# A change to a kernel

A Trainium2 kernel in raw Bass for eight cores. Each change is traced through the code before it is run; then its result is given, and at the end why.

## The inputs

The reference program's inputs, by name, type and shape, before any split over the cores:

~~~text
L0_attn_hidden_states: float32 [8, 2048, 2048]
L0_attn_slope_rate: float32 [16, 1, 1]
L0_attn_w_qkv: float32 [6144, 2048]
L0_attn_w_gate: float32 [2048, 2048]
L0_attn_w_out: float32 [2048, 2048]
L0_attn_norm_w: float32 [2048]
L0_ffn_pweight: float32 [2048, 2048, 4]
L0_ffn_nweight: float32 [2048, 2048, 4]
L0_ffn_exps: float32 [4]
L0_ffn_bexps: float32 [4]
L0_ffn_mask_weight: float32 [4]
L0_ffn_scale: float32 [1]
L0_ffn_pbias: float32 [2048, 4]
L0_ffn_nbias: float32 [2048, 4]
L0_ffn_biasscale: float32 [1]
~~~

## The kernel

This version passes the check below.

~~~python
import contextlib
import numpy as np
import concourse.bass as bass
import concourse.mybir as mybir
from concourse.bass_utils import run_bass_kernel_spmd
F32 = mybir.dt.float32
BF16 = mybir.dt.bfloat16
I32 = mybir.dt.int32
AF = mybir.ActivationFunctionType
ALU = mybir.AluOpType
NCORES = 8
T = 2048
D = 2048
NH = 16
HD = 128
NTT = T // 128
NFC = D // 128
NTG = T // 512
NBITS = 4
NW = 5
NX = 5
NHEADG = NH * 16
NG = NFC * NTG
_CO = {}
_off = 0
for _name, _w in [("id", 128), ("rampq", 128), ("idx", 128), ("tri", 128), ("rampk", 1),
                  ("slope", NH), ("pb2", NH * NBITS), ("nb2", NH * NBITS), ("exps", NBITS),
                  ("mw", NBITS), ("bexps", NBITS), ("scale", 1), ("bscale", 1)]:
    _CO[_name] = (_off, _off + _w)
    _off += _w
CW = _off
def make_groups():
    groups = []
    for tg in range(NTG):
        groups += [("v", 0, 4 * tg + i) for i in range(4)]
        groups += [(kind, 0, tg) for kind in ("k", "q", "gate")]
    for h in range(1, NH):
        groups += [("k", h, tg) for tg in range(NTG)]
        if h % 4 == 0:
            groups += [("v", h, tt) for tt in range(NTT)]
        groups += [(kind, h, tg) for kind in ("q", "gate") for tg in range(NTG)]
    groups += [("F", 0, tg) for tg in range(NTG)]
    for fc in range(NFC):
        if fc + 1 < NFC:
            groups += [("F", fc + 1, tg) for tg in range(NTG)]
        groups += [("O", fc, tg) for tg in range(NTG)]
    return groups
GROUPS = make_groups()
INDEX = {g: G for G, g in enumerate(GROUPS)}
def make_slabs():
    slabs = []
    for kind, h, i in GROUPS:
        if i == 0:
            if kind != "v":
                slabs.append((kind, h, 0, INDEX[kind, h, NTG - 1]))
            elif h > 0:
                slabs += [("v", h, part, INDEX["v", h, NTT - 1]) for part in range(4)]
    return slabs
SLABS = make_slabs()
SLAB_OF = {slab[:3]: w for w, slab in enumerate(SLABS)}
BASE = [0 if h == 0 else INDEX["k", h, 0] for h in range(NH)]
def is_ffn(w):
    return SLABS[w][0] == "F"
def nth_in_slot(w):
    return sum(1 for v in range(w % NW, w + 1, NW) if is_ffn(v) == is_ffn(w))
def make_order():
    order = {G: [] for G in range(len(GROUPS))}
    for tt in range(2, NTT):
        order[INDEX["v", 0, tt] - 2].append(("x", tt, 0))
    place = []
    for h in range(NH):
        if h == 0:
            at = dict(k=(13, 27), kv=(15, 16, 28, 29), sc=(16, 17, 25, 29), o=(23, 24, 30, 31),
                      ss=(25, 26, 32, 33))
        elif h % 4 == 0:
            at = dict(k=(2, 4), kv=(10, 14, 18, 22), sc=(23, 24, 25, 26), o=(25, 26, 27, 28),
                      ss=(27, 28, 29, 30))
        else:
            at = dict(k=(2, 4), kv=(5, 6, 7, 8), sc=(7, 8, 9, 10), o=(9, 10, 11, 12),
                      ss=(11, 12, 13, 14))
        for rank, kind in enumerate(("k", "kv", "o", "sc", "ss")):
            for c, s in enumerate(at[kind]):
                place.append((BASE[h] + s, rank, h, c, kind))
    for G, _, h, c, kind in sorted(place):
        order[G].append((kind, h, c))
    pieces = []
    for h in range(1, NH):
        if h == 1:
            starts = (1, 4)
        elif h % 4 == 0:
            starts = (-4, -1, 2, 5, 8, 11, 14, 17)
        elif h in (2, 6, 9, 11, 14):
            starts = (-4, -1, 2, 5)
        else:
            starts = (-4, -1, 2)
        pieces += [BASE[h] + s for s in starts]
    for u, G in enumerate(pieces):
        order[G].append(("wt", u, 0))
        order[G + 1].append(("wt", u, 1))
        order[G + 2].append(("wc", u, 0))
        order[G + 3].append(("wc", u, 1))
    for g in range(NTG):
        order[NHEADG + 6].append(("rb", g, 0))
    return order, pieces
def build_program():
    nc = bass.Bass("TRN2", target_bir_lowering=False)
    def din(name, shape):
        return nc.dram_tensor(name, list(shape), F32, kind="ExternalInput").ap()
    x_ap = din("x", (T, D))
    xT_ap = din("xT", (D, T))
    wproj_ap = din("wproj", (NH, 3, 128, NFC * 128))
    wv_ap = din("wv", (NH // 4, 4, 128, NFC * 128))
    wout_ap = din("wout", (NFC, 128, NH * 128))
    pn_ap = din("pn", (NFC, 4, 128, 4096))
    consts_ap = din("consts", (128, CW))
    normw_ap = din("normw", (128, NH))
    outT_ap = nc.dram_tensor("outT", [D, T], F32, kind="ExternalOutput").ap()
    wffn_dram = nc.dram_tensor("wffn_scr", [NFC, 128, NFC * 128], BF16, kind="Internal").ap()
    es = contextlib.ExitStack()
    def sb(stack, name, shape, dtype):
        return stack.enter_context(nc.sbuf_tensor(name, list(shape), dtype))
    def ps(name):
        return es.enter_context(nc.psum_tensor(name, [128, 512], F32))
    pP = [ps(f"pP{i}") for i in range(3)]
    pKV = ps("pKV")
    pSC = ps("pSC")
    pO = ps("pO")
    pSS = ps("pSS")
    pX = [pO[:].bitcast(BF16), pSS[:].bitcast(BF16)]
    pRB = [pKV, pSC, pO, pKV]
    id_bf = sb(es, "id_bf", (128, 128), BF16)
    ones_w = sb(es, "ones_w", (128, 224), BF16)
    biasW = sb(es, "biasW", (128, NFC), F32)
    normw = sb(es, "normw_sb", (128, NH), F32)
    kdec = sb(es, "kdec", (128, NH), F32)
    bd = sb(es, "bd", (128, NH), F32)
    cpos = sb(es, "cpos", (128, NBITS), F32)
    xnT = sb(es, "xnT", (128, NFC * T), BF16)
    wsl = [sb(es, f"wsl{i}", (128, NFC * 128), BF16) for i in range(NW)]
    csb = sb(es, "csb", (128, CW), F32)
    nslope = sb(es, "nslope", (128, NH), F32)
    krel = sb(es, "krel", (128, NH), F32)
    sgm = sb(es, "sgm", (128, NBITS), F32)
    btmp = sb(es, "btmp", (128, NH * NBITS), F32)
    bcnt = sb(es, "bcnt", (128, NFC), F32)
    bacc = sb(es, "bacc", (128, NFC), F32)
    babs = sb(es, "babs", (128, NFC), F32)
    bsgn = sb(es, "bsgn", (128, NFC), F32)
    mv = sb(es, "mv", (128, NTT * 2), F32)
    y_c = sb(es, "y_c", (128, NTT), F32)
    r_c = sb(es, "r_c", (128, NTT), F32)
    t_c = sb(es, "t_c", (128, NTT), F32)
    esA = contextlib.ExitStack()
    sb(esA, "heads0to3", (128, 4 * T), BF16)
    xtile = [sb(esA, f"xtile{i}", (128, D), F32) for i in range(NX)]
    xntok = [sb(esA, f"xntok{i}", (128, D), BF16) for i in range(2)]
    esA.close()
    O_sb = sb(es, "O_sb", (128, NH * T), BF16)
    esH = contextlib.ExitStack()
    pnr = [sb(esH, f"pnr{i}", (128, 4096), BF16) for i in range(2)]
    wv0 = [pnr[i // 2][:, (i % 2) * 2048:(i % 2 + 1) * 2048] for i in range(4)]
    wst = [sb(esH, f"wst{i}", (128, 512), BF16) for i in range(2)]
    wacc = sb(esH, "wacc", (128, 512), F32)
    bns = wacc[:, 0:NTT * 24]
    k_td = sb(esH, "k_td", (128, T), BF16)
    k_dim = sb(esH, "k_dim", (128, T), BF16)
    q_dim = sb(esH, "q_dim", (128, T), BF16)
    gate = sb(esH, "gate", (128, T), BF16)
    kv_bf = sb(esH, "kv_bf", (128, T), BF16)
    qdec_all = sb(esH, "qdec_all", (128, NH * 128), BF16)
    mask_all = sb(esH, "mask_all", (128, NH * 128), BF16)
    sT = [sb(esH, f"sT{i}", (128, 512), BF16) for i in range(2)]
    kv_f = sb(esH, "kv_f", (128, 512), F32)
    sq = [sb(esH, f"sq{i}", (128, 512), BF16) for i in range(2)]
    esH.close()
    esD = contextlib.ExitStack()
    xT_fc = [sb(esD, f"xT_fc{i}", (128, T), F32) for i in range(2)]
    g_t = [sb(esD, f"g_t{i}", (128, 512), BF16) for i in range(2 * NTG)]
    sel_f = sb(esD, "sel_f", (128, 512), F32)
    rv = sb(esD, "rv", (128, 512), F32)
    ry = sb(esD, "ry", (128, 512), F32)
    rt = sb(esD, "rt", (128, 512), F32)
    rsq_rep = sb(esD, "rsq_rep", (128, T), F32)
    s1 = [sb(esD, f"s1_{i}", (128, 512), F32) for i in range(2)]
    outb = [sb(esD, f"outb{i}", (128, 512), F32) for i in range(4)]
    esD.close()
    def cc(name):
        a, b = _CO[name]
        return csb[:, a:b]
    semstack = contextlib.ExitStack()
    def sem(name):
        return semstack.enter_context(nc.semaphore(name))
    d_cst = sem("d_cst")
    d_nw = sem("d_nw")
    d_v0 = sem("d_v0")
    d_x = [sem(f"d_x{i}") for i in range(NX)]
    d_w = [sem(f"d_w{i}") for i in range(NW)]
    d_wf = [sem(f"d_wf{i}") for i in range(NW)]
    d_pn = [sem(f"d_pn{i}") for i in range(2)]
    d_kt = [sem(f"d_kt{i}") for i in range(2)]
    d_wst = [sem(f"d_wst{i}") for i in range(2)]
    d_xT = [sem(f"d_xT{i}") for i in range(2)]
    d_out = [sem(f"d_out{i}") for i in range(4)]
    pe_x = sem("pe_x")
    pe_proj = sem("pe_proj")
    pe_kv = sem("pe_kv")
    pe_sc = sem("pe_sc")
    pe_o = sem("pe_o")
    pe_ss = sem("pe_ss")
    pe_rb = sem("pe_rb")
    v_own = sem("v_own")
    v_id = sem("v_id")
    v_ramp = sem("v_ramp")
    v_clip = sem("v_clip")
    v_bias = sem("v_bias")
    v_mv = sem("v_mv")
    v_xn = sem("v_xn")
    v_tr = sem("v_tr")
    v_kv = sem("v_kv")
    v_kvb = sem("v_kvb")
    v_sT = sem("v_sT")
    v_q = sem("v_q")
    v_gate = sem("v_gate")
    v_og = sem("v_og")
    v_w = sem("v_w")
    v_ry = sem("v_ry")
    v_rsq = sem("v_rsq")
    v_mulr = sem("v_mulr")
    v_mulg = sem("v_mulg")
    v_fin = sem("v_fin")
    g_own = sem("g_own")
    g_rstd = sem("g_rstd")
    a_dec = sem("a_dec")
    a_sgm = sem("a_sgm")
    a_bias = sem("a_bias")
    a_xev = sem("a_xev")
    a_proj = sem("a_proj")
    a_sq = sem("a_sq")
    a_pn = sem("a_pn")
    a_rb = sem("a_rb")
    a_rt = sem("a_rt")
    order, pieces = make_order()
    def ones_at(g):
        return ones_w[:, 96 - 32 * g:224 - 32 * g]
    def wait_bank(e, G):
        kind, a, b = GROUPS[G]
        if kind == "gate":
            e.wait_ge(v_gate, 4 * a + b + 1)
        elif kind == "F":
            e.wait_ge(a_proj, NHEADG + 4 * a + b + 1)
        elif kind == "O":
            e.wait_ge(v_mulr, 4 * a + b + 1)
        else:
            e.wait_ge(a_proj, G + 1)
    def wait_slab(e, w):
        if is_ffn(w):
            e.wait_ge(d_wf[w % NW], 16 * nth_in_slot(w))
        else:
            e.wait_ge(d_w[w % NW], 16 * nth_in_slot(w))
    def tensor_program(e):
        def x_transposes(tt):
            e.wait_ge(v_xn, tt + 1)
            if tt > 0:
                e.wait_ge(a_xev, 2 * tt)
            for half in range(2):
                for s in range(8):
                    fc = half * 8 + s
                    i = e.transpose(pX[half][:, s * 128:(s + 1) * 128],
                                    xntok[tt % 2][:, fc * 128:(fc + 1) * 128], id_bf[:])
                i.then_inc(pe_x, 1)
        def attention(kind, h, c):
            vt = h * T
            if kind == "kv":
                e.wait_ge(v_tr, 2 * h + 1 + c // 2)
                if 4 * h + c > 0:
                    e.wait_ge(v_kv, 4 * h + c)
                for i in range(4):
                    j = 4 * c + i
                    r = e.matmul(pKV[:, i * 128:(i + 1) * 128], k_td[:, j * 128:(j + 1) * 128],
                                 O_sb[:, vt + j * 128:vt + (j + 1) * 128], start=True, stop=True)
                r.then_inc(pe_kv, 1)
            elif kind == "sc":
                if 4 * h + c > 0:
                    e.wait_ge(v_sT, 4 * h + c)
                for i in range(4):
                    j = 4 * c + i
                    r = e.matmul(pSC[:, i * 128:(i + 1) * 128], k_dim[:, j * 128:(j + 1) * 128],
                                 q_dim[:, j * 128:(j + 1) * 128], start=True, stop=True)
                r.then_inc(pe_sc, 1)
            elif kind == "o":
                e.wait_ge(v_q, 4 * h + c + 1)
                if h == 0 and c == 0:
                    e.wait_ge(a_xev, 2 * NTT)
                if h == 0 and c >= 2:
                    e.wait_ge(v_kvb, c + 1)
                if 4 * h + c > 0:
                    e.wait_ge(v_og, 4 * h + c)
                for i in range(4):
                    j = 4 * c + i
                    if j > 0:
                        e.matmul(pO[:, i * 128:(i + 1) * 128], kv_bf[:, (j - 1) * 128:j * 128],
                                 q_dim[:, j * 128:(j + 1) * 128], start=True, stop=False)
                    r = e.matmul(pO[:, i * 128:(i + 1) * 128],
                                 O_sb[:, vt + j * 128:vt + (j + 1) * 128],
                                 sT[c % 2][:, i * 128:(i + 1) * 128], start=(j == 0), stop=True)
                r.then_inc(pe_o, 1)
            else:
                e.wait_ge(a_sq, 4 * h + c + 1)
                e.matmul(pSS[:], ones_at(c), sq[c % 2][:], start=(h == 0 and c == 0),
                         stop=(h == NH - 1 and c == 3)).then_inc(pe_ss, 1)
        e.wait_ge(v_id, 1)
        x_transposes(0)
        x_transposes(1)
        for G, (kind, a, b) in enumerate(GROUPS):
            if kind == "v":
                if a == 0:
                    e.wait_ge(a_xev, 2 * (b + 1))
                    if b == 0:
                        e.wait_ge(d_v0, 64)
                    slabs = wv0
                else:
                    w = SLAB_OF["v", a, 0]
                    if b == 0:
                        for part in range(4):
                            wait_slab(e, w + part)
                    slabs = [wsl[(w + part) % NW] for part in range(4)]
            else:
                w = SLAB_OF[kind, a, 0]
                rhs = O_sb if kind == "O" else xnT
                if kind == "O" and a == 0 and b == 0:
                    e.wait_ge(v_og, 4 * NH)
                if b == 0:
                    wait_slab(e, w)
            if G >= 3:
                wait_bank(e, G - 3)
            for c in range(NFC):
                if kind == "v":
                    i = e.matmul(pP[G % 3][:], xnT[:, c * T + b * 128:c * T + (b + 1) * 128],
                                 slabs[c // 4][:, (c % 4) * 512:(c % 4 + 1) * 512],
                                 start=(c == 0), stop=(c == NFC - 1))
                else:
                    i = e.matmul(pP[G % 3][:], wsl[w % NW][:, c * 128:(c + 1) * 128],
                                 rhs[:, c * T + b * 512:c * T + (b + 1) * 512],
                                 start=(c == 0), stop=(c == NFC - 1))
            i.then_inc(pe_proj, 1)
            for kind, a, b in order[G]:
                if kind == "x":
                    x_transposes(a)
                elif kind in ("kv", "sc", "o", "ss"):
                    attention(kind, a, b)
                elif kind == "rb":
                    if a == 0:
                        e.wait_ge(v_rsq, 1)
                    if a == 3:
                        e.wait_ge(a_rb, 1)
                    e.matmul(pRB[a][:], sel_f[:, a * 128:(a + 1) * 128], rv[:],
                             start=True, stop=True).then_inc(pe_rb, 1)
    def vector_program(e):
        own = [0]
        def mark(i):
            own[0] += 1
            i.then_inc(v_own, 1)
        def settle():
            e.wait_ge(v_own, own[0])
        def token_stats(tt):
            e.wait_ge(d_x[tt % NX], 16 * (tt // NX + 1))
            for p in range(4):
                i = e.bn_stats(out=bns[:, tt * 24 + 6 * p:tt * 24 + 6 * p + 6],
                               in_=xtile[tt % NX][:, p * 512:(p + 1) * 512])
            mark(i)
            settle()
            e.bn_aggr(out=mv[:, 2 * tt:2 * tt + 2],
                      in_=bns[:, tt * 24:tt * 24 + 24]).then_inc(v_mv, 1)
        def token_norm(tt):
            e.wait_ge(g_rstd, tt + 1)
            if tt >= 2:
                e.wait_ge(pe_x, 2 * (tt - 1))
            e.tensor_scalar(out=xntok[tt % 2][:], in0=xtile[tt % NX][:],
                            scalar1=mv[:, 2 * tt:2 * tt + 1], scalar2=r_c[:, tt:tt + 1],
                            op0=ALU.subtract, op1=ALU.mult).then_inc(v_xn, 1)
        def attention(kind, h, c):
            n = 4 * h + c
            if kind == "k":
                e.wait_ge(d_kt[c], 16 * (h + 1))
                half = k_td[:, c * 1024:(c + 1) * 1024]
                e.tensor_scalar_mul(out=half, in0=half,
                                    scalar1=kdec[:, h:h + 1]).then_inc(v_tr, 1)
            elif kind == "kv":
                e.wait_ge(pe_kv, n + 1)
                if n > 0:
                    e.wait_ge(v_kvb, n)
                last = 3 if c < 3 else 2
                for i in range(last + 1):
                    if c == 0 and i == 0:
                        r = e.tensor_copy(out=kv_f[:, 0:128], in_=pKV[:, 0:128])
                    else:
                        p = (i + 3) % 4
                        if i > 0:
                            settle()
                        r = e.scalar_tensor_tensor(out=kv_f[:, i * 128:(i + 1) * 128],
                                                   in0=kv_f[:, p * 128:(p + 1) * 128],
                                                   scalar=bd[:, h:h + 1],
                                                   in1=pKV[:, i * 128:(i + 1) * 128],
                                                   op0=ALU.mult, op1=ALU.add)
                    if i < last:
                        mark(r)
                r.then_inc(v_kv, 1)
                e.wait_ge(v_kv, n + 1)
                w = (last + 1) * 128
                e.tensor_copy(out=kv_bf[:, c * 512:c * 512 + w], in_=kv_f[:, 0:w]).then_inc(v_kvb, 1)
            elif kind == "sc":
                e.wait_ge(pe_sc, n + 1)
                e.tensor_tensor(out=sT[c % 2][:].rearrange("p (j m) -> p j m", m=128),
                                in0=pSC[:].rearrange("p (j m) -> p j m", m=128),
                                in1=mask_all[:, h * 128:(h + 1) * 128].unsqueeze(1).broadcast_to(
                                    [128, 4, 128]), op=ALU.mult).then_inc(v_sT, 1)
                qv = q_dim[:, c * 512:(c + 1) * 512].rearrange("p (j m) -> p j m", m=128)
                e.tensor_tensor(out=qv, in0=qv,
                                in1=qdec_all[:, h * 128:(h + 1) * 128].unsqueeze(1).broadcast_to(
                                    [128, 4, 128]), op=ALU.mult).then_inc(v_q, 1)
            elif kind == "o":
                e.wait_ge(a_sq, n + 1)
                e.wait_ge(v_gate, n + 1)
                e.scalar_tensor_tensor(out=O_sb[:, h * T + c * 512:h * T + (c + 1) * 512], in0=pO[:],
                                       scalar=normw[:, h:h + 1], in1=gate[:, c * 512:(c + 1) * 512],
                                       op0=ALU.mult, op1=ALU.mult).then_inc(v_og, 1)
        def weight_piece(u, part):
            b = u % 2
            if part == 0:
                e.wait_ge(a_pn, 2 * u + 2)
                mark(e.tensor_sub(out=pnr[b][:, 0:2048], in0=pnr[b][:, 0:2048],
                                  in1=pnr[b][:, 2048:4096]))
                settle()
                mark(e.tensor_scalar_mul(out=wacc[:], in0=pnr[b][:, 0:512], scalar1=cpos[:, 0:1]))
                settle()
                mark(e.scalar_tensor_tensor(out=wacc[:], in0=pnr[b][:, 512:1024], scalar=cpos[:, 1:2],
                                            in1=wacc[:], op0=ALU.mult, op1=ALU.add))
                return
            settle()
            mark(e.scalar_tensor_tensor(out=wacc[:], in0=pnr[b][:, 1024:1536], scalar=cpos[:, 2:3],
                                        in1=wacc[:], op0=ALU.mult, op1=ALU.add))
            settle()
            if u >= 2:
                e.wait_ge(d_wst[b], 16 * (u // 2))
            e.scalar_tensor_tensor(out=wst[b][:], in0=pnr[b][:, 1536:2048], scalar=cpos[:, 3:4],
                                   in1=wacc[:], op0=ALU.mult, op1=ALU.add).then_inc(v_w, 1)
        def bias_counts():
            e.wait_ge(a_bias, 2)
            mark(e.tensor_single_scalar(out=bcnt[:], in_=babs[:], scalar=0.5, op=ALU.is_ge))
            for k in range(1, 15):
                settle()
                mark(e.scalar_tensor_tensor(out=bcnt[:], in0=babs[:], scalar=k + 0.5, in1=bcnt[:],
                                            op0=ALU.is_ge, op1=ALU.add))
            settle()
            mark(e.tensor_mul(out=bcnt[:], in0=bcnt[:], in1=bsgn[:]))
            settle()
            e.tensor_scalar(out=biasW[:], in0=bcnt[:], scalar1=1.0 / 15.0, scalar2=cc("bscale"),
                            op0=ALU.mult, op1=ALU.mult).then_inc(v_bias, 1)
        def piece_factors():
            e.wait_ge(a_sgm, 1)
            mark(e.tensor_scalar(out=sgm[:], in0=sgm[:], scalar1=0.5, scalar2=0.5,
                                 op0=ALU.mult, op1=ALU.add))
            settle()
            mark(e.tensor_mul(out=cpos[:], in0=sgm[:], in1=cc("exps")))
            settle()
            mark(e.tensor_scalar(out=cpos[:], in0=cpos[:], scalar1=cc("scale"), scalar2=0.5,
                                 op0=ALU.mult, op1=ALU.mult))
        def cut_masks(h0, h1):
            e.wait_ge(a_dec, 1)
            mv3 = mask_all[:, h0 * 128:h1 * 128].rearrange("p (h m) -> p h m", m=128)
            mark(e.tensor_tensor(out=mv3, in0=mv3, in1=cc("tri").unsqueeze(1).broadcast_to(
                [128, h1 - h0, 128]), op=ALU.mult))
        e.wait_ge(d_cst, 16)
        e.tensor_scalar_mul(out=krel[:], in0=cc("slope"), scalar1=cc("rampk"))
        e.tensor_scalar_mul(out=nslope[:], in0=cc("slope"), scalar1=-1.0).then_inc(v_ramp, 1)
        e.tensor_copy(out=id_bf[:], in_=cc("id")).then_inc(v_id, 1)
        mark(e.memset(ones_w[:], 0.0))
        settle()
        e.memset(ones_w[:, 96:128], 1.0)
        mark(e.tensor_sub(out=btmp[:], in0=cc("pb2"), in1=cc("nb2")))
        btr = btmp[:].rearrange("p (g n) -> p n g", n=NBITS)
        bx = cc("bexps")
        settle()
        mark(e.tensor_scalar_mul(out=bacc[:], in0=btr[:, 0, :], scalar1=bx[:, 0:1]))
        for n in range(1, NBITS):
            settle()
            mark(e.scalar_tensor_tensor(out=bacc[:], in0=btr[:, n, :], scalar=bx[:, n:n + 1],
                                        in1=bacc[:], op0=ALU.mult, op1=ALU.add))
        settle()
        e.tensor_scalar(out=bacc[:], in0=bacc[:], scalar1=1.0, scalar2=-1.0,
                        op0=ALU.min, op1=ALU.max).then_inc(v_clip, 1)
        token_stats(0)
        for tt in range(4):
            token_stats(tt + 1)
            token_norm(tt)
        for G, (group, ga, gb) in enumerate(GROUPS):
            for kind, tt, _ in order[G]:
                if kind == "x":
                    if tt + 3 < NTT:
                        token_stats(tt + 3)
                    if tt + 2 < NTT:
                        token_norm(tt + 2)
            if G == 14:
                cut_masks(0, 1)
            if G == 22:
                e.wait_ge(d_nw, 16)
            if G == 27:
                cut_masks(1, NH)
                piece_factors()
            if G == BASE[4] + 6:
                bias_counts()
            if group == "O":
                fc, tg = ga, gb
                gi = 4 * fc + tg
                par, ob = gi % 2, gi % 4
                e.wait_ge(pe_proj, G + 1)
                if fc == 0:
                    e.wait_ge(a_rb, tg + 1)
                e.tensor_tensor(out=s1[par][:], in0=pP[G % 3][:],
                                in1=rsq_rep[:, tg * 512:(tg + 1) * 512],
                                op=ALU.mult).then_inc(v_mulr, 1)
                e.wait_ge(v_mulr, gi + 1)
                e.wait_ge(a_proj, NHEADG + gi + 1)
                e.tensor_tensor(out=s1[par][:], in0=s1[par][:], in1=g_t[gi % 8][:],
                                op=ALU.mult).then_inc(v_mulg, 1)
                e.wait_ge(v_mulg, gi + 1)
                if tg == 0:
                    e.wait_ge(d_xT[fc % 2], 16 * (fc // 2 + 1))
                if gi >= 4:
                    e.wait_ge(d_out[ob], 16 * (gi // 4))
                e.tensor_tensor(out=outb[ob][:], in0=s1[par][:],
                                in1=xT_fc[fc % 2][:, tg * 512:(tg + 1) * 512],
                                op=ALU.add).then_inc(v_fin, 1)
            for kind, a, b in order[G]:
                if kind in ("k", "kv", "sc", "o"):
                    attention(kind, a, b)
                elif kind == "ss" and a == NH - 1 and b == 3:
                    e.wait_ge(pe_ss, 4 * NH)
                    e.wait_ge(pe_o, 4 * NH)
                    mark(e.memset(sel_f[:], 0.0))
                    settle()
                    for g in range(NTG):
                        e.memset(sel_f[32 * g:32 * g + 1, g * 128:(g + 1) * 128], 1.0)
                    e.tensor_scalar(out=ry[:], in0=pSS[:], scalar1=1.0 / D, scalar2=1e-6,
                                    op0=ALU.mult, op1=ALU.add).then_inc(v_ry, 1)
                    e.wait_ge(a_rt, 1)
                    mark(e.reciprocal(out=rv[:], in_=rt[:]))
                    settle()
                    mark(e.tensor_mul(out=rt[:], in0=rv[:], in1=rv[:]))
                    settle()
                    mark(e.tensor_mul(out=rt[:], in0=rt[:], in1=ry[:]))
                    settle()
                    mark(e.tensor_scalar(out=rt[:], in0=rt[:], scalar1=-0.5, scalar2=1.5,
                                         op0=ALU.mult, op1=ALU.add))
                    settle()
                    e.tensor_mul(out=rv[:], in0=rv[:], in1=rt[:]).then_inc(v_rsq, 1)
            if group == "gate":
                tg = gb
                e.wait_ge(a_proj, G + 1)
                e.tensor_scalar(out=gate[:, tg * 512:(tg + 1) * 512], in0=pP[G % 3][:], scalar1=0.5,
                                scalar2=0.5, op0=ALU.mult, op1=ALU.add).then_inc(v_gate, 1)
            for kind, a, b in order[G]:
                if kind == "wc":
                    weight_piece(a, b)
    def scalar_program(e):
        def x_evict(tt):
            xv = xnT[:].rearrange("p (c t) -> p c t", t=T)
            for half in range(2):
                e.wait_ge(pe_x, 2 * tt + half + 1)
                e.copy(out=xv[:, half * 8:(half + 1) * 8, tt * 128:(tt + 1) * 128],
                       in_=pX[half].rearrange("p (s t) -> p s t", t=128)).then_inc(a_xev, 1)
        e.wait_ge(v_ramp, 1)
        for h in range(NH):
            e.activation(out=qdec_all[:, h * 128:(h + 1) * 128], in_=cc("rampq"), func=AF.Exp,
                         scale=nslope[:, h:h + 1])
            e.activation(out=mask_all[:, h * 128:(h + 1) * 128], in_=cc("idx"), func=AF.Exp,
                         scale=nslope[:, h:h + 1])
        e.activation(out=kdec[:], in_=krel[:], func=AF.Exp, scale=-1.0)
        e.activation(out=bd[:], in_=cc("slope"), func=AF.Exp, scale=-128.0).then_inc(a_dec, 1)
        e.wait_ge(v_clip, 1)
        e.activation(out=babs[:], in_=bacc[:], func=AF.Abs, scale=15.0).then_inc(a_bias, 1)
        e.activation(out=bsgn[:], in_=bacc[:], func=AF.Sign).then_inc(a_bias, 1)
        x_evict(0)
        x_evict(1)
        for G, (group, ga, gb) in enumerate(GROUPS):
            if group in ("k", "q"):
                e.wait_ge(pe_proj, G + 1)
                dst = k_dim if group == "k" else q_dim
                e.activation(out=dst[:, gb * 512:(gb + 1) * 512], in_=pP[G % 3][:],
                             func=AF.Silu).then_inc(a_proj, 1)
                if group == "k" and gb % 2 == 1:
                    half = gb // 2
                    if ga > 0:
                        e.wait_ge(pe_kv, 4 * (ga - 1) + 2 * half + 2)
                    e.wait_ge(a_proj, G + 1)
                    e.dma_start_transpose(
                        out=k_td[:, half * 1024:(half + 1) * 1024].rearrange("p (j d) -> p j d", d=128),
                        in_=k_dim[:, half * 1024:(half + 1) * 1024]).then_inc(d_kt[half], 16)
            elif group == "v":
                e.wait_ge(pe_proj, G + 1)
                dst = O_sb[:, ga * T:(ga + 4) * T].rearrange("p (h t) -> p h t", t=T)
                e.activation(out=dst[:, :, gb * 128:(gb + 1) * 128],
                             in_=pP[G % 3][:].rearrange("p (h d) -> p h d", d=128),
                             func=AF.Silu).then_inc(a_proj, 1)
            elif group == "gate":
                e.wait_ge(pe_proj, G + 1)
                e.activation(out=pP[G % 3][:], in_=pP[G % 3][:], func=AF.Tanh,
                             scale=0.5).then_inc(a_proj, 1)
            elif group == "F":
                gi = 4 * ga + gb
                e.wait_ge(pe_proj, G + 1)
                if gi == 0:
                    e.wait_ge(v_bias, 1)
                    e.wait_ge(v_w, 64)
                    e.wait_ge(d_wst[0], 16 * 32)
                    e.wait_ge(d_wst[1], 16 * 32)
                if ga > 1:
                    e.wait_ge(v_mulg, gi - 7)
                e.activation(out=g_t[gi % 8][:], in_=pP[G % 3][:], func=AF.Silu,
                             bias=biasW[:, ga:ga + 1]).then_inc(a_proj, 1)
            if G == 26:
                e.activation(out=sgm[:], in_=cc("mw"), func=AF.Tanh, scale=0.5).then_inc(a_sgm, 1)
            for kind, a, b in order[G]:
                if kind == "x":
                    x_evict(a)
                elif kind == "o":
                    n = 4 * a + b
                    e.wait_ge(pe_o, n + 1)
                    if n >= 2:
                        e.wait_ge(pe_ss, n - 1)
                    e.activation(out=sq[b % 2][:], in_=pO[:], func=AF.Square).then_inc(a_sq, 1)
                elif kind == "ss" and a == NH - 1 and b == 3:
                    e.wait_ge(v_ry, 1)
                    e.activation(out=rt[:], in_=ry[:], func=AF.Sqrt).then_inc(a_rt, 1)
                elif kind == "wt":
                    if b == 0:
                        e.wait_ge(d_pn[a % 2], 16 * (a // 2 + 1))
                    half = pnr[a % 2][:, b * 2048:(b + 1) * 2048]
                    e.activation(out=half, in_=half, func=AF.Tanh, scale=0.5).then_inc(a_pn, 1)
                elif kind == "rb":
                    e.wait_ge(pe_rb, a + 1)
                    e.copy(out=rsq_rep[:, a * 512:(a + 1) * 512], in_=pRB[a][:]).then_inc(a_rb, 1)
    def sync_program(e):
        def spill(u):
            e.wait_ge(v_w, u + 1)
            e.dma_start(out=wffn_dram[u // 4, :, (u % 4) * 512:(u % 4) * 512 + 512],
                        in_=wst[u % 2][:]).then_inc(d_wst[u % 2], 16)
        def load_ffn(fc):
            w = SLAB_OF["F", fc, 0]
            e.wait_ge(pe_proj, SLABS[w - NW][3] + 1)
            e.wait_ge(d_wst[1], 16 * min(32, 2 * fc + 2))
            e.wait_ge(d_wst[0], 16 * min(32, 2 * fc + 2))
            e.dma_start(out=wsl[w % NW][:], in_=wffn_dram[fc]).then_inc(d_wf[w % NW], 16)
        def load_xT(fc):
            e.dma_start(out=xT_fc[fc % 2][:],
                        in_=xT_ap[fc * 128:(fc + 1) * 128, :]).then_inc(d_xT[fc % 2], 16)
        e.dma_start(out=csb[:], in_=consts_ap).then_inc(d_cst, 16)
        for tt in range(NTT):
            if tt >= NX:
                e.wait_ge(v_xn, tt - NX + 1)
            e.dma_start(out=xtile[tt % NX][:],
                        in_=x_ap[tt * 128:(tt + 1) * 128, :]).then_inc(d_x[tt % NX], 16)
            if tt == 3:
                e.dma_start(out=normw[:], in_=normw_ap).then_inc(d_nw, 16)
        for u in range(61):
            spill(u)
        load_ffn(0)
        spill(61)
        load_ffn(1)
        spill(62)
        spill(63)
        load_xT(0)
        load_xT(1)
        load_ffn(2)
        for fc in range(NFC):
            for tg in range(NTG):
                gi = 4 * fc + tg
                e.wait_ge(v_fin, gi + 1)
                e.dma_start(out=outT_ap[fc * 128:(fc + 1) * 128, tg * 512:(tg + 1) * 512],
                            in_=outb[gi % 4][:]).then_inc(d_out[gi % 4], 16)
            if fc + 2 < NFC:
                load_xT(fc + 2)
            if fc + 3 < NFC:
                load_ffn(fc + 3)
        for i in range(4):
            e.wait_ge(d_out[i], 16 * (NG // 4))
    def gpsimd_program(e):
        def load_slab(w):
            kind, a, part, _ = SLABS[w]
            if kind == "v":
                src = wv_ap[a // 4, part]
            elif kind == "O":
                src = wout_ap[a]
            else:
                src = wproj_ap[a, ("k", "q", "gate").index(kind)]
            e.dma_start(out=wsl[w % NW][:], in_=src).then_inc(d_w[w % NW], 16)
        def load_piece(u):
            e.dma_start(out=pnr[u % 2][:], in_=pn_ap[u // 4, u % 4]).then_inc(d_pn[u % 2], 16)
        own = [0]
        def mark(i):
            own[0] += 1
            i.then_inc(g_own, 1)
        def settle():
            e.wait_ge(g_own, own[0])
        def token_rstd(tt):
            c = slice(tt, tt + 1)
            e.wait_ge(v_mv, tt + 1)
            mark(e.tensor_scalar(out=y_c[:, c], in0=mv[:, 2 * tt + 1:2 * tt + 2], scalar1=1e-5,
                                 scalar2=None, op0=ALU.add))
            settle()
            mark(e.tensor_scalar(out=r_c[:, c].bitcast(I32), in0=y_c[:, c].bitcast(I32), scalar1=-0.5,
                                 scalar2=1597463007.0, op0=ALU.mult, op1=ALU.add))
            for k in range(3):
                settle()
                mark(e.tensor_mul(out=t_c[:, c], in0=r_c[:, c], in1=r_c[:, c]))
                settle()
                mark(e.tensor_mul(out=t_c[:, c], in0=t_c[:, c], in1=y_c[:, c]))
                settle()
                mark(e.tensor_scalar(out=t_c[:, c], in0=t_c[:, c], scalar1=-0.5, scalar2=1.5,
                                     op0=ALU.mult, op1=ALU.add))
                settle()
                i = e.tensor_mul(out=r_c[:, c], in0=r_c[:, c], in1=t_c[:, c])
                if k < 2:
                    mark(i)
            i.then_inc(g_rstd, 1)
        for part in range(4):
            e.dma_start(out=wv0[part], in_=wv_ap[0, part]).then_inc(d_v0, 16)
        for tt in range(NTT):
            token_rstd(tt)
            if tt < NW:
                load_slab(tt)
        for G in range(len(GROUPS)):
            for w in range(NW, len(SLABS)):
                if SLABS[w - NW][3] == G and not is_ffn(w):
                    e.wait_ge(pe_proj, G + 1)
                    load_slab(w)
            if G == INDEX["v", 0, NTT - 1]:
                e.wait_ge(pe_proj, G + 1)
                load_piece(0)
                load_piece(1)
            for kind, u, part in order[G]:
                if kind == "wc" and part == 1 and u + 2 < 64:
                    e.wait_ge(v_w, u + 1)
                    load_piece(u + 2)
    with nc.Block() as block:
        @block.tensor
        def _(e):
            tensor_program(e)
        @block.vector
        def _(e):
            vector_program(e)
        @block.scalar
        def _(e):
            scalar_program(e)
        @block.sync
        def _(e):
            sync_program(e)
        @block.gpsimd
        def _(e):
            gpsimd_program(e)
    semstack.close()
    es.close()
    return nc
def host_inputs(inputs):
    def arr(name):
        return np.asarray(inputs[name], dtype=np.float32)
    x = arr("L0_attn_hidden_states")
    slope = arr("L0_attn_slope_rate").reshape(NH)
    w_qkv = arr("L0_attn_w_qkv").reshape(NH, 3, HD, NFC, 128)
    w_gate = arr("L0_attn_w_gate").reshape(NH, 1, HD, NFC, 128)
    w_out = arr("L0_attn_w_out")
    norm_w = arr("L0_attn_norm_w")
    pweight = arr("L0_ffn_pweight")
    nweight = arr("L0_ffn_nweight")
    C = np.ascontiguousarray
    consts = np.zeros((128, CW), dtype=np.float32)
    def setc(name, val):
        a, b = _CO[name]
        consts[:, a:b] = val
    p = np.arange(128, dtype=np.float32).reshape(128, 1)
    m = np.arange(128, dtype=np.float32).reshape(1, 128)
    setc("id", np.eye(128, dtype=np.float32))
    setc("rampq", m + 1.0)
    setc("idx", np.maximum(m - p, 0.0))
    setc("tri", (m >= p).astype(np.float32))
    setc("rampk", 127.0 - p)
    setc("slope", slope.reshape(1, NH))
    setc("pb2", arr("L0_ffn_pbias").reshape(NH, 128, NBITS).transpose(1, 0, 2).reshape(128, NH * NBITS))
    setc("nb2", arr("L0_ffn_nbias").reshape(NH, 128, NBITS).transpose(1, 0, 2).reshape(128, NH * NBITS))
    setc("exps", arr("L0_ffn_exps").reshape(1, NBITS))
    setc("mw", arr("L0_ffn_mask_weight").reshape(1, NBITS))
    setc("bexps", arr("L0_ffn_bexps").reshape(1, NBITS))
    setc("scale", arr("L0_ffn_scale").reshape(1, 1))
    setc("bscale", arr("L0_ffn_biasscale").reshape(1, 1))
    w4 = np.concatenate([w_qkv[:, 1:2], w_qkv[:, 0:1], w_gate], axis=1)
    wproj = C(w4.transpose(0, 1, 4, 3, 2)).reshape(NH, 3, 128, NFC * 128)
    wv = w_qkv[:, 2].reshape(4, 4, HD, 4, 4, 128)
    wv = C(wv.transpose(0, 3, 5, 4, 1, 2)).reshape(4, 4, 128, NFC * 128)
    wout = C(w_out.reshape(NFC, 128, NH, 128).transpose(0, 3, 2, 1)).reshape(NFC, 128, NH * 128)
    pn = np.stack([pweight, nweight]).reshape(2, NFC, 128, 4, 4, 128, NBITS)
    pn = C(pn.transpose(1, 3, 5, 0, 6, 4, 2)).reshape(NFC, 4, 128, 4096)
    shared = {
        "wproj": wproj,
        "wv": wv,
        "wout": wout,
        "pn": pn,
        "consts": consts,
        "normw": C(norm_w.reshape(NH, 128).T),
    }
    in_maps = []
    for c in range(NCORES):
        im = dict(shared)
        im["x"] = C(x[c])
        im["xT"] = C(x[c].T)
        in_maps.append(im)
    return in_maps
def kernel(**inputs):
    in_maps = host_inputs(inputs)
    nc = build_program()
    res = run_bass_kernel_spmd(nc, in_maps, core_ids=list(range(NCORES)))
    out = np.stack([np.ascontiguousarray(r["outT"].T) for r in res.results])
    return out
~~~

## The check

Each version is built for the chip and then run in the instruction-level simulator with its race detector on. The run must end, and the outputs must be finite and agree with the reference within bounds. A version can fail by a data race, a semaphore race, a deadlock, NaN or inf, wrong values, a read of memory that it has not written, or a refusal by the build. The simulator fills memory that was never written with NaN and refuses most reads of bytes that still belong to an earlier tile.

## Change 1, to the kernel above

~~~diff
--- before.py
+++ after.py
@@ -70,14 +70,14 @@
     place = []
     for h in range(NH):
         if h == 0:
-            at = dict(k=(13, 27), kv=(15, 16, 28, 29), sc=(16, 17, 25, 29), o=(23, 24, 30, 31),
-                      ss=(25, 26, 32, 33))
+            at = dict(k=(16, 29), kv=(18, 19, 30, 31), sc=(19, 20, 25, 29), o=(23, 24, 32, 33),
+                      ss=(25, 26, 34, 35))
         elif h % 4 == 0:
-            at = dict(k=(2, 4), kv=(10, 14, 18, 22), sc=(23, 24, 25, 26), o=(25, 26, 27, 28),
+            at = dict(k=(5, 7), kv=(10, 14, 18, 22), sc=(23, 24, 25, 26), o=(25, 26, 27, 28),
                       ss=(27, 28, 29, 30))
         else:
-            at = dict(k=(2, 4), kv=(5, 6, 7, 8), sc=(7, 8, 9, 10), o=(9, 10, 11, 12),
-                      ss=(11, 12, 13, 14))
+            at = dict(k=(5, 7), kv=(7, 8, 9, 10), sc=(9, 10, 11, 12), o=(11, 12, 13, 14),
+                      ss=(13, 14, 15, 16))
         for rank, kind in enumerate(("k", "kv", "o", "sc", "ss")):
             for c, s in enumerate(at[kind]):
                 place.append((BASE[h] + s, rank, h, c, kind))
@@ -86,13 +86,13 @@
     pieces = []
     for h in range(1, NH):
         if h == 1:
-            starts = (1, 4)
+            starts = (2, 5)
         elif h % 4 == 0:
-            starts = (-4, -1, 2, 5, 8, 11, 14, 17)
+            starts = (-2, 1, 4, 7, 10, 13, 16, 19)
         elif h in (2, 6, 9, 11, 14):
-            starts = (-4, -1, 2, 5)
+            starts = (-3, 0, 3, 5)
         else:
-            starts = (-4, -1, 2)
+            starts = (-2, 1, 4)
         pieces += [BASE[h] + s for s in starts]
     for u, G in enumerate(pieces):
         order[G].append(("wt", u, 0))
@@ -586,6 +586,8 @@
             if group in ("k", "q"):
                 e.wait_ge(pe_proj, G + 1)
                 dst = k_dim if group == "k" else q_dim
+                if group == "k" and ga > 0 and gb % 2 == 0:
+                    e.wait_ge(d_kt[gb // 2], 16 * ga)
                 e.activation(out=dst[:, gb * 512:(gb + 1) * 512], in_=pP[G % 3][:],
                              func=AF.Silu).then_inc(a_proj, 1)
                 if group == "k" and gb % 2 == 1:
~~~

### Trace

1. The diff, in order.
- `make_order`, h = 0: `k` moves from (13, 27) to (16, 29), `kv` to (18, 19, 30, 31), `sc` to (19, 20, 25, 29), `o` c = 2, 3 to 32, 33, `ss` c = 2, 3 to 34, 35. Touched, among others: `k_td`, `k_dim`, `kv_bf`, `sT`, `q_dim`, pKV, pSC, pO, pSS.
- h % 4 == 0: only `k`, to (5, 7).
- Other heads: `k` (5, 7); `kv`, `sc`, `o`, `ss` all two later.
- `starts`: the weight pieces move; `pnr`, `wacc`, `wst`, `d_pn`, `v_w`, `d_wst`.
- ACT: `e.wait_ge(d_kt[gb // 2], 16 * ga)` before a k activation with even gb and ga > 0.

2. Group numbers. Head 0 has v at 0-3, 7-10, 14-17, 21-24; k at 4, 11, 18, 25; q at 5, 12, 19, 26; gate at 6, 13, 20, 27. BASE is 28, 40, 52, 64, 92, 104, 116, 128, 156, 168, 180, 192, 220, 232, 244 for heads 1 to 15; NHEADG is 256. A plain head has k at 0-3, q at 4-7, gate at 8-11.

3. Head 0, first half. The ACT transpose of half 0 is issued at group 11. DVE `k` at 16 waits `d_kt[0]` for 16. PE `kv` c = 0 at 18 waits `v_tr` 1; c = 1 at 19 waits `v_kv` 1, given by DVE at 18. `order[19]` starts with x tile 12. PE needs `v_xn` 13 and `a_xev` 24, both from earlier steps; DVE `token_norm(14)` needs `pe_x` 26, given by those transposes before `kv`. At 20, x tile 13 needs `a_xev` 26 from ACT at 19, and `token_norm(15)` needs `pe_x` 28. No cycle here.

4. Does `o` c = 0 at 23 have its `kv_bf`? It waits only `v_q` 1 and has no `v_kvb` wait. DVE's `order[19]` runs `kv` c = 1 before `sc` c = 0 by rank, so `v_q` 1 follows both state copies on a queue that the Trainium skill's PSUM page calls strict FIFO. c = 2, 3 have `e.wait_ge(v_kvb, c + 1)`, met by DVE at 30 and 31.

5. Head 0, second half, against head 1. Half 1 is transposed at 25; DVE scales it at 29; PE reads it at 30 and 31 after `v_tr` 2. ACT at 29 refills half 0 after `pe_kv` 2 (PE at 19). ACT at 31 refills half 1 after `pe_kv` 4, which is posted in PE's `order[31]`. Can that hang? PE's `kv` c = 3 needs `v_kv` 3 from DVE at 30, and PE group 31 needs `a_proj` 29 from ACT at 28. Neither needs ACT at 31, so it proceeds.

6. `k_dim` reuse. Head 1 rewrites quarter 0 at ACT 28 and quarter 2 at 30. The delayed `kv` no longer supplies an early proof that the transpose DMA finished reading. The added wait does: at ga = 1, `d_kt[0]` 16 before 28 and `d_kt[1]` 16 before 30; at ga = 15, 240. The count is exact, since this head's own transpose is issued later by the same engine. Both are issued earlier on ACT (11, 25), so the wait ends. The odd gb follows in order. PE's `sc` read of quarter 3 at 29 precedes `pe_proj` 32, which ACT awaits at 31. For plain heads `sc` c = 0..3 at 9-12 lies ahead of the overwrites at 12-15: even c = 3 at 12 precedes the write at 15.

7. `q_dim` reuse. Head 0 `o` c = 2, 3 at 32, 33 read quarters 2, 3; ACT overwrites them at 34, 35 after `pe_proj` 35, 36. Plain heads: `o` at 11-14 against ACT writes at 16-19. Inputs to `sc`: at 9, group 9 has waited the bank of group 6, so q quarters 0 to 2 exist; at 10 the bank of group 7 covers quarter 3.

8. Plain head, middle trip, h = 2, BASE 40. Transposes at ACT 41, 43; DVE `k` at 45, 47; `kv` at 47-50; `sc` 49-52; `o` 51-54; `ss` 53-56. `kv` c = 2 at 49 waits `v_tr` 6, given at 47. `o` c = 0 at 51 precedes `sc` c = 2 in rank, so `sT[0]` is read before `pe_sc` lets DVE rewrite it. `v_q` at 49 follows `kv` c = 2 on DVE. ACT `o` c = 2 at 53 needs `pe_ss` for c = 0, posted in `order[53]` after PE's own `o` c = 2; that `ss` needs only the older `a_sq`. The next head's `kv` at 59 writes `kv_bf` after `o` c = 3 at 54. `gate` is rewritten at 60 by DVE, after the `o` read at 54. For h = 4, `k` at 69, 71 precedes `kv` at 74.

9. Weight pieces: 2 + 3·8 + 5·4 + 6·3 = 64. Starts run 30, 33, 37, 40, 43, 45, 50, 53, 56, 62, ..., 229, 232, 235, 237, 242, 245, 248. The smallest gap is 2 (43, 45): `wc` at 45, 46, then 47, 48, so `wacc` is never interleaved. Piece u is loaded after `wc` of u - 2 at its start + 3; two gaps total at least 5, so ACT waits on an earlier step. The first `wc` at 32 follows `piece_factors` at 27, and the piece's `settle()` covers `cpos`.

10. Spill order. `load_ffn(0)` waits for `pe_proj` 240 ahead of spill 61; piece 63's final stage at DVE 251 needs spill 61. `load_ffn(1)` needs 244. PE reaches both without DVE 251. ACT at 256 needs `v_w` 64 and both `d_wst` 512; all come from steps before 256.

11. Tail. `o` of head 15 now runs at 255-258 and `ss` at 257-260, overlapping F0. Does g_t overwrite live attention data? In the stacked layout g_t0-3 (16384-20480) cover `wst` and `wacc`, freed by those waits; g_t4-7 cover `k_td`, written from ACT 260, whereas PE `kv` ended at 254. `sel_f`, `rv`, `ry`, `rt` cover `k_dim` and `q_dim`, after `pe_ss` 64 and `pe_o` 64. `rsq_rep` covers `gate` and `kv_bf`, written after `pe_rb`, hence after `v_rsq`. `sq` lies above `outb`. `xT_fc` covers `pnr`, loaded after `v_w` 64.

12. Tail progress. DVE and ACT do the rsq at 260; PE `rb` at 262 waits `v_rsq`; ACT copies at 262; O starts at 264 after `v_og` 64. PE group 258 needs `v_gate` 64 from DVE 255, which first does `o` c = 0, whose PE half is in `order[255]`. No cycle.

13. Weighing: no fault was found. The riskiest access is ACT's rewrite of `k_dim` while the earlier transpose might still read it, closed by `e.wait_ge(d_kt[gb // 2], 16 * ga)`. Next is ACT's wait at 31, which step 5 closes. The forecast is a pass.

Verdict before the run: it passes the check (chance of passing: 93 in 100).

### Result

The version passed the check. It also gave the right result on a Trainium2 chip.

## Why change 1 passed

A near version failed with a data race:

~~~text
RaceCondition: Single-core race (core 0)
WRITE(k_dim) without proper synchronization with prior op READ(k_dim) that updates d_kt1 to 16, but this WRITE only waited on d_kt1 >= 0. The prior op is SDMA packets on HWDGE queue of Activation (qActDynamicHW) engines 0,1,2,3,4,5,6,7,8,9,10,11,12,13,14,15 (#1 on engine 0).
Prior Instruction I-11313 : ACT DmaTransposeAnt out=[dt.bfloat16@k_td_set+1024:[[2048, 128], [128, 8], [1, 128]]] in=[dt.bfloat16@k_dim_set+1024:[[2048, 128], [1, 1024]]] tile_src_rows=16 tile_src_cols=128  update:S[d_kt1]+=16
[cut]
~~~

From that version to this one:

~~~diff
--- before.py
+++ after.py
@@ -587,4 +587,6 @@
                 e.wait_ge(pe_proj, G + 1)
                 dst = k_dim if group == "k" else q_dim
+                if group == "k" and ga > 0 and gb % 2 == 0:
+                    e.wait_ge(d_kt[gb // 2], 16 * ga)
                 e.activation(out=dst[:, gb * 512:(gb + 1) * 512], in_=pP[G % 3][:],
                              func=AF.Silu).then_inc(a_proj, 1)
~~~

The pass rests on one order: the head 0 transpose of half 1 must finish reading `k_dim` before ACT writes head 1's quarter 2 there, at group 30.

In the kernel before the change that order came indirectly. DVE's `k` waited `d_kt[1]` for 16 and raised `v_tr` to 2 at 27. PE's `kv` c = 2 waited for it in `order[28]`, and ACT's `pe_proj` wait for 31 at group 30 came later on PE's queue. The change moves `k` to 29 and this `kv` to 30, after the increment to 31, so the chain no longer reaches ACT in time.

The added `e.wait_ge(d_kt[gb // 2], 16 * ga)` replaces it: `d_kt[1]` at 16 before that write. The near version lacks only these two lines. Its message names the transpose that raises `d_kt1` to 16, reading `k_dim_set+1024`, and a WRITE that waited for `d_kt1 >= 0`. The write's group is not printed; by the code it is group 30, since the `pe_proj` 32 that ACT awaits at 31 already follows this `kv`.

The DMA page states that only the full 16 on a DMA's semaphore means that all its data has landed, and so that its source has been read; the message shows that issue on ACT's queue does not stand in for it. Half 0 stays ordered through `kv` c = 0 at 18 as well.

The trace in hindsight. The forecast was right. Step 6 decided it: it named the `k_dim` rewrite and its new wait, and step 13 ranked it riskiest. One phrase there is too wide: "no longer supplies an early proof", said of quarters 0 and 2. It holds for quarter 2. For quarter 0, PE passes `v_tr` 1 at 18, long before the `pe_proj` 29 that ACT awaits at group 28, and plain heads also keep the proof, with `kv` at 7 to 10 against writes from 12. Step 4's "waits only `v_q` 1" is also too narrow: that `o` waits `a_xev` 32 as well; the step's conclusion stands.

The other counts recompute: 64 pieces, `pe_proj` 240 and 244, g_t0-3 at 16384-20480. The pass agrees with steps 5, 10 and 12 on hangs. The chip's right result is separate evidence for the passing version; the near version's chip behaviour is not run.

To carry over. When a change delays the consumer of a DMA's result, recheck who proves to the engine that rewrites the DMA's source that its read is finished: follow the chain to the exact semaphore count that engine awaits, for the first reuse too.
